# A change to a kernel

A Trainium2 kernel in raw Bass. Each change is traced through the code before it is run; then its result is given, and at the end why.

## The inputs

The reference program's inputs, by name, type and shape:

~~~text
L0_attn_a_x: float32 [2, 1024, 128]
L0_attn_a_W_qk: float32 [128, 2048]
L0_attn_a_W_out: float32 [1024, 128]
L0_attn_b_W_in: float32 [128, 512]
L0_attn_b_b_in: float32 [512]
L0_attn_b_conv_w: float32 [256, 3]
L0_attn_b_conv_b: float32 [256]
L0_attn_b_W_dt: float32 [256, 64]
L0_attn_b_b_dt: float32 [64]
L0_attn_b_W_B: float32 [256, 64]
L0_attn_b_b_B: float32 [64]
L0_attn_b_W_C: float32 [256, 64]
L0_attn_b_b_C: float32 [64]
L0_attn_b_W_si: float32 [64, 256]
L0_attn_b_b_si: float32 [256]
L0_attn_b_D: float32 [256]
L0_attn_b_W_out: float32 [256, 128]
L0_attn_b_b_out: float32 [128]
L0_ffn_gate_w: float32 [128, 16]
L0_ffn_gate_b: float32 [16]
L0_ffn_shared_wg: float32 [128, 64]
L0_ffn_shared_wu: float32 [128, 64]
L0_ffn_shared_wd: float32 [64, 128]
L0_ffn_experts_wg: float32 [16, 128, 64]
L0_ffn_experts_wu: float32 [16, 128, 64]
L0_ffn_experts_wd: float32 [16, 64, 128]
~~~

## The kernel

This version passes the check below. Parts that the changes do not touch are left out, as marked.

~~~python
from contextlib import ExitStack
import concourse.bass as bass
from concourse import mybir
FP32 = mybir.dt.float32
F32R = mybir.dt.float32r
BF16 = mybir.dt.bfloat16
I32 = mybir.dt.int32
ALU = mybir.AluOpType
ACT = mybir.ActivationFunctionType
AX = mybir.AxisListType
P = 128
BATCH, SEQ, D = 2, 1024, 128
TOKENS = BATCH * SEQ
TILES = TOKENS // P
BANK = 512
GROUPS = TOKENS // BANK
PER = BANK // P
EPS = 1e-5
HEADS, DH = 16, 64
PAIRS = HEADS // 2
QT = SEQ // P
BETA = DH ** -0.5
MASKED = -3.0e38
EXPERTS, INTER = 16, 64
STEPS = EXPERTS // 2 + 1
INNER, STATE, TAPS = 256, 64, 3
def wait(eng, sem, value):
    if not isinstance(value, int) or value > 0:
        eng.wait_ge(sem, value)
def bcast(ap, n):
    return ap.unsqueeze(2).to_broadcast([ap.shape[0], ap.shape[1], n])
class Scope:
    def __init__(self, nc, tag):
        self.nc, self.tag, self.stack = nc, tag, ExitStack()
    def __enter__(self):
        self.stack.__enter__()
        return self
    def __exit__(self, *a):
        return self.stack.__exit__(*a)
    def sb(self, name, shape, dt=FP32):
        return self.stack.enter_context(self.nc.sbuf_tensor(f"{self.tag}_{name}", shape, dt))
    def ps(self, name, n=1):
        banks = [self.stack.enter_context(self.nc.psum_tensor(f"{self.tag}_{name}{i}", [P, BANK], FP32))
                 for i in range(n)]
        return banks if n > 1 else banks[0]
    def sem(self, name):
        return self.stack.enter_context(self.nc.semaphore(f"{self.tag}_{name}"))
def layernorm_transposed(nc, s, k, load, banks, xn, sq, sync_first, vector_first, gpsimd_work):
    EARLY = GROUPS // BATCH
# ... lines 50 to 60 left out
    def grp(t, n):
        return t[:, n * PER:(n + 1) * PER, :]
    def cols(t, n):
        return t[:, n * PER:(n + 1) * PER]
    def turn(pe, n):
        pe.wait_ge(normed, n + 1)
        for j in range(PER):
            last = pe.transpose(tp[n][:, j * P:(j + 1) * P], xn[:, n * PER + j, :], k.ident[:, :])
        last.then_inc(transposed, 1)
    def high_part(act, n):
        act.wait_ge(transposed, n + 1)
        act.activation(k.xhi[:, n * BANK:(n + 1) * BANK], tp[n][:, :], ACT.Copy).then_inc(high, 1)
    def low_part(dve, n):
        dve.wait_ge(high, n + 1)
        c = slice(n * BANK, (n + 1) * BANK)
        dve.tensor_tensor(k.xlo[:, c], tp[n][:, :], k.xhi[:, c].bitcast(FP32), ALU.subtract).then_inc(low, 1)
    with nc.Block() as block:
        @block.sync
        def _(sp):
            load(sp, x_loaded)
            sync_first(sp)
        @block.gpsimd
        def _(pool):
            gpsimd_work(pool)
        @block.vector
        def _(dve):
            vector_first(dve)
            for n in range(GROUPS):
                dve.wait_ge(x_loaded[n], 16)
                dve.reduce_sum(cols(tot, n), grp(k.x, n), AX.X).then_inc(summed, 1)
            dve.wait_ge(summed, GROUPS)
            dve.tensor_scalar(mean[:, :], tot[:, :], 1.0 / D, None, ALU.mult).then_inc(meaned, 1)
# ... lines 93 to 96 left out
            for n in range(GROUPS):
                dve.wait_ge(squared, n + 1)
                dve.reduce_sum(cols(tot, n), grp(sq, n), AX.X).then_inc(summed, 1)
            dve.wait_ge(summed, 2 * GROUPS)
            dve.tensor_scalar(var[:, :], tot[:, :], 1.0 / D, EPS, ALU.mult, ALU.add).then_inc(varied, 1)
            dve.wait_ge(rooted, 1)
            dve.reciprocal(rstd[:, :], sd[:, :]).then_inc(inverted, 1)
# ... lines 104 to 110 left out
        def _(act):
            for n in range(GROUPS):
                act.wait_ge(centred, n + 1)
                act.activation(grp(sq, n), grp(xn, n), ACT.Square).then_inc(squared, 1)
            act.wait_ge(varied, 1)
            act.activation(sd[:, :], var[:, :], ACT.Sqrt).then_inc(rooted, 1)
            for n in range(EARLY):
                high_part(act, n)
        @block.tensor
        def _(pe):
            for n in range(EARLY):
                turn(pe, n)
    def later(piece):
        def issue(eng):
            for n in range(EARLY, GROUPS):
                piece(eng, n)
        return issue
    return later(turn), later(high_part), later(low_part), low
HALF = QT // 2
UNITS = PAIRS * BATCH
SLOTS = [[(0, 0, 4)], [(1, 1, 4), (3, 3, 4)], [(2, 2, 4), (6, 6, 8)], [(0, 4, 8)], [(1, 4, 8)], [(2, 4, 8)],
         [(3, 4, 8)], [(4, 4, 8)], [(5, 5, 8), (7, 7, 8)]]
NSLOT = len(SLOTS)
MAX_FILLS = [[(0, 0, 1, 0), (1, 0, 2, P)], [(3, 0, 4, 0)], [(2, 0, 3, 0)], [(4, 0, 4, 0)], [(5, 0, 4, 0)],
             [(6, 4, 7, 0)], [(6, 0, 4, 0)], [(7, 0, 4, 0)], [(4, 4, 5, 0), (5, 4, 6, P)], [(7, 4, 8, 0)]]
NMAX = len(MAX_FILLS)
BURSTS = [[(0, 0), (1, 0), (2, 0), (1, 1)], [(3, 0), (2, 1)], [(4, 0)], [(5, 0), (6, 0)], [(7, 0), (8, 0), (8, 1)]]
NBURST = len(BURSTS)
ROUNDS = [[("S", 0)], [("S", 1), ("M", 0), ("S", 2), ("M", 1)], [("S", 3), ("M", 2), ("S", 4), ("M", 3), ("M", 4)],
          [("S", 5), ("M", 5), ("S", 6), ("M", 6), ("M", 7)], [("M", 8), ("S", 7), ("M", 9), ("S", 8)]]
FIRST_OF_HALF = {0: 0, 1: 1}
BURST_OF = [max(r for r, b in enumerate(BURSTS) if any(s == slot for s, _ in b)) for slot in range(NSLOT)]
SUM_NEEDS = [1, 0, 1, 2, 4, 2, 5, 6, 7, 8, 8]
NSUM = len(SUM_NEEDS)
HALF_SUMS = [4, NSUM]
SUMMED_AT = [1, 2, 5, 4, 4, 6, 7, 8, 10]
def ring_uses():
    uses = [("K", 0, 0), ("Q", 0, 0), ("T", 0, 0)] + [("M", 0, m) for m in range(NMAX)] + [("K", 1, 0)]
    for unit in range(UNITS):
        more = unit + 1 < UNITS
        for r, row in enumerate(ROUNDS):
            if r == 0 and more:
                uses.append(("T", unit + 1, 0))
            uses += [(what, unit if what == "S" else unit + 1, n) for what, n in row if what == "S" or more]
            if r == 0 and more:
                uses.append(("Q", unit + 1, 0))
# ... lines 157 to 159 left out
def attention(nc, k, w_qk, load_x, load_w_out):
    uses = ring_uses()
    number = {use: i for i, use in enumerate(uses)}
    with Scope(nc, "at") as s:
        def two(name, dt=F32R):
            return [s.sb(f"{name}{u}", [P, SEQ], dt) for u in range(2)]
        qh, ql, kh, kl, m_rows = two("qh"), two("ql"), two("kh"), two("kl"), two("m_rows")
        probs = s.sb("probs", [P, 2, NSLOT * BANK])
        sums = k.x[:, :, :].rearrange("p t d -> p (t d)").rearrange("p (l q) -> p l q", l=2)
        k_nat = [s.sb(f"k_nat{u}", [P, QT, P]) for u in range(3)]
        k_t = k.room[:, 0:SEQ]
        w_raw = s.sb("w_raw", [P, 2, P])
        w_hi = [s.sb(f"w_hi{i}", [P, 2, P], F32R) for i in range(2)]
        w_lo = [s.sb(f"w_lo{i}", [P, 2, P], F32R) for i in range(2)]
        inv = [s.sb(f"inv{h}", [P, BANK]) for h in range(2)]
        half_max = s.sb("half_max", [P, 2, QT, 2])
        row_max = s.sb("row_max", [P, 2, DH])
        neg_pick = s.sb("neg_pick", [P, QT])
        ones_r = s.sb("ones_r", [P, P], F32R)
        ones = s.sb("ones", [P, DH])
        eye2, mask2 = s.sb("eye2", [P, 2, P], BF16), s.sb("mask2", [P, 2, P], BF16)
        ring = [s.stack.enter_context(nc.psum_tensor(f"at_ring{i}", [P, 2, BANK], FP32)) for i in range(3)]
        out_ps, misc = s.ps("out"), s.ps("misc")
        consts, cleared = s.sem("consts"), s.sem("cleared")
        w_loaded, w_split = s.sem("w_loaded"), s.sem("w_split")
        proj_ready, hi_done, lo_done, kt_done = s.sem("proj_ready"), s.sem("hi_done"), s.sem("lo_done"), s.sem("kt_done")
        knat_ps_ready, knat_done = s.sem("knat_ps_ready"), s.sem("knat_done")
        max_ready, max_taken, row_max_done = s.sem("max_ready"), s.sem("max_taken"), s.sem("row_max_done")
        rows_ps_ready, rows_done = s.sem("rows_ps_ready"), s.sem("rows_done")
        scores_ready, exp_done, av_done, summed = s.sem("scores_ready"), s.sem("exp_done"), s.sem("av_done"), s.sem("summed_up")
        den_ready, ln_done, inv_done, out_used = s.sem("den_ready"), s.sem("ln_done"), s.sem("inv_done"), s.sem("out_used")
        wq_view = w_qk.rearrange("d (a c) -> d a c", a=2)
        def rows(l):
            return slice(DH * l, DH * l + DH)
        def pair(what, unit, n=0):
            return ring[number[(what, unit, n)] % 3]
        def pair_free(pe, what, unit, n=0):
            at = number[(what, unit, n)] - 3
            if at < 0:
                return
            before, u, m = uses[at]
            if before == "S":
                pe.wait_ge(exp_done, NSLOT * u + m + 1)
            if before == "M":
                pe.wait_ge(max_taken, NMAX * u + m + 1)
            if before == "K":
                pe.wait_ge(hi_done, 2 * u + 1)
            if before == "Q":
                pe.wait_ge(lo_done, 2 * u + 2)
            if before == "T":
                pe.wait_ge(knat_done, u + 1)
        def at_slot(slot, seg=0):
            return slot * BANK + P * sum(b - a for _, a, b in SLOTS[slot][:seg])
        def part(slot, seg, a, b):
            at = at_slot(slot, seg) - P * SLOTS[slot][seg][1]
            return probs[:, :, at + a * P:at + b * P]
        def load_w(sp, p):
            wait(sp, w_split, 2 * p)
            sp.dma_start(w_raw[:, :, :], wq_view[:, :, p * P:(p + 1) * P]).then_inc(w_loaded, 16)
        def split_w(pool, p):
            pool.wait_ge(w_loaded, 16 * (p + 1))
            wait(pool, proj_ready, 4 * (p - 1))
            pool.tensor_copy(w_hi[p % 2][:, :, :], w_raw[:, :, :]).then_inc(w_split, 1)
            pool.wait_ge(w_split, 2 * p + 1)
            pool.tensor_tensor(w_lo[p % 2][:, :, :], w_raw[:, :, :], w_hi[p % 2][:, :, :].bitcast(FP32),
                               ALU.subtract).then_inc(w_split, 1)
        def set_up(pool):
            split_w(pool, 0)
            pool.memset(eye2[:, :, :], 0.0).then_inc(consts, 1)
            pool.memset(mask2[:, :, :], 0.0).then_inc(consts, 1)
            pool.memset(neg_pick[:, :], 0.0).then_inc(consts, 1)
            pool.wait_ge(consts, 3)
            for l in range(2):
                pool.affine_select(out=eye2[rows(l), :, :], in_=eye2[rows(l), :, :], compare_op=ALU.not_equal, fill=1.0,
                                   base=0, pattern=[[DH, 2], [-1, P]], channel_multiplier=1).then_inc(consts, 1)
                pool.affine_select(out=mask2[rows(l), :, :], in_=mask2[rows(l), :, :], compare_op=ALU.is_ge, fill=MASKED,
                                   base=0, pattern=[[DH, 2], [-1, P]], channel_multiplier=1).then_inc(consts, 1)
                pool.affine_select(out=neg_pick[rows(l), :], in_=neg_pick[rows(l), :], compare_op=ALU.not_equal, fill=-1.0,
                                   base=0, pattern=[[-1, QT]], channel_multiplier=1).then_inc(consts, 1)
        def clear(dve):
            dve.memset(ones_r[:, :].bitcast(FP32), 1.0).then_inc(cleared, 1)
            dve.memset(ones[:, :], 1.0).then_inc(cleared, 1)
            dve.memset(row_max[:, :, :], 0.0).then_inc(cleared, 1)
            dve.memset(half_max[:, :, :, :], MASKED).then_inc(cleared, 1)
        room = [k.attn_t[:, i * TOKENS:(i + 1) * TOKENS].rearrange("p (t d) -> p t d", t=TILES) for i in range(2)]
        turn_rest, high_rest, low_rest, x_low = layernorm_transposed(
            nc, s, k, load_x, [out_ps, misc, ring[2][:, 0, :], ring[2][:, 1, :]], room[0], room[1],
            lambda sp: load_w(sp, 0), clear, set_up)
        with nc.Block() as block:
            @block.sync
            def _(sp):
                for p in range(1, PAIRS):
                    load_w(sp, p)
                sp.wait_ge(knat_ps_ready, UNITS)
                sp.wait_ge(lo_done, 2 * UNITS - 1)
                load_w_out(sp)
            @block.gpsimd
            def _(pool):
                def add_up(unit, n):
# ... lines 259 to 263 left out
                    wait(pool, summed, NSUM * unit + n)
                    def add(a, b, left, right):
                        return pool.tensor_tensor(sums[:, :, a * P:b * P], left, right, ALU.add)
                    def more(a, b, slot, seg):
                        return add(a, b, sums[:, :, a * P:b * P], part(slot, seg, a, b))
                    if n == 0:
                        done = add(1, 4, part(0, 0, 1, 4), part(1, 0, 1, 4))
                    elif n == 1:
                        done = pool.tensor_copy(sums[:, :, 0:P], part(0, 0, 0, 1))
# ... lines 273 to 276 left out
                    elif n == 4:
                        done = add(4, 8, part(3, 0, 4, 8), part(4, 0, 4, 8))
                    elif n == 5:
                        done = more(6, 8, 2, 1)
# ... lines 281 to 297 left out
            def _(act):
                def keys_high(unit):
                    act.wait_ge(proj_ready, 2 * unit + 1)
                    if unit:
                        act.wait_ge(knat_ps_ready, unit)
                        act.wait_ge(lo_done, 2 * unit - 1)
                    bank = pair("K", unit)[:, :, :].rearrange("p h c -> p (h c)")
                    act.activation(k_t, bank, ACT.Copy).then_inc(kt_done, 1)
                    act.activation(kh[unit % 2][:, :], bank, ACT.Copy).then_inc(hi_done, 1)
                def queries_high(unit):
                    act.wait_ge(proj_ready, 2 * unit + 2)
                    bank = pair("Q", unit)[:, :, :].rearrange("p h c -> p (h c)")
                    act.activation(qh[unit % 2][:, :], bank, ACT.Copy).then_inc(hi_done, 1)
                def natural_keys(unit):
                    act.wait_ge(knat_ps_ready, unit + 1)
                    for l in range(2):
                        last = act.activation(k_nat[unit % 3][:, :, rows(l)],
                                              pair("T", unit)[:, l, :].rearrange("p (t c) -> p t c", t=QT), ACT.Copy)
                    last.then_inc(knat_done, 1)
                def invert(g, half):
                    n = 2 * g + half
                    act.wait_ge(den_ready, 2 * n + 2)
                    wait(act, out_used, n - 1)
                    act.activation(inv[half][:, :], misc[:, :], ACT.Ln).then_inc(ln_done, 1)
                    act.wait_ge(ln_done, n + 1)
                    act.activation(inv[half][:, :], inv[half][:, :], ACT.Exp, scale=-1.0).then_inc(inv_done, 1)
                def exponentials(unit, slot):
                    act.wait_ge(scores_ready, 2 * (NSLOT * unit + slot) + 2)
                    if unit:
                        act.wait_ge(av_done, 2 * (NBURST * (unit - 1) + BURST_OF[slot]) + 2)
                        act.wait_ge(summed, NSUM * (unit - 1) + SUMMED_AT[slot] + 1)
                    act.activation(probs[:, :, slot * BANK:(slot + 1) * BANK], pair("S", unit, slot)[:, :, :], ACT.Exp,
                                   scale=BETA).then_inc(exp_done, 1)
                act.preload_act_table_set("natural_log_exp_and_others")
                keys_high(0)
# ... lines 333 to 352 left out
                invert(UNITS - 1, 1)
            @block.vector
            def _(dve):
                def keys_low(unit):
                    dve.wait_ge(hi_done, 2 * unit + 1)
                    dve.tensor_tensor(kl[unit % 2][:, :], k_t, kh[unit % 2][:, :].bitcast(FP32), ALU.subtract)\
                       .then_inc(lo_done, 1)
                def queries_low(unit):
                    dve.wait_ge(hi_done, 2 * unit + 2)
                    bank = pair("Q", unit)[:, :, :].rearrange("p h c -> p (h c)")
                    dve.tensor_tensor(ql[unit % 2][:, :], bank, qh[unit % 2][:, :].bitcast(FP32), ALU.subtract)\
                       .then_inc(lo_done, 1)
                def maxima(unit, m):
                    dve.wait_ge(max_ready, 2 * (NMAX * unit + m) + 2)
                    for i, a, b, at in MAX_FILLS[m]:
                        last = dve.reduce_max(half_max[:, :, i, int(a > 0)], pair("M", unit, m)[:, :, at:at + (b - a) * P],
                                              AX.X)
                    last.then_inc(max_taken, 1)
                def join_maxima(unit):
                    dve.wait_ge(max_taken, NMAX * (unit + 1))
                    wait(dve, rows_ps_ready, 2 * unit)
                    dve.reduce_max(row_max[:, :, 0:QT], half_max[:, :, :, :], AX.X).then_inc(row_max_done, 1)
                def max_rows(unit):
                    dve.wait_ge(rows_ps_ready, 2 * unit + 2)
                    dve.tensor_tensor(m_rows[unit % 2][:, :].rearrange("r (i q) -> r i q", i=QT),
                                      misc[:, 0:P].unsqueeze(1).to_broadcast([P, QT, P]), bcast(neg_pick[:, :], P), ALU.mult)\
                       .then_inc(rows_done, 1)
                def scale_out(g, half):
                    dve.wait_ge(inv_done, 2 * g + half + 1)
                    dve.wait_ge(av_done, 2 * (NBURST * g + (NBURST if half else 1)))
                    at = (g // BATCH) * TOKENS + (g % BATCH) * SEQ + half * BANK
                    dve.tensor_tensor(k.attn_t[:, at:at + BANK], out_ps[:, :], inv[half][:, :], ALU.mult)\
                       .then_inc(out_used, 1)
                keys_low(0)
                queries_low(0)
                low_rest(dve)
                for m in range(NMAX):
                    maxima(0, m)
                join_maxima(0)
                keys_low(1)
                dve.wait_ge(consts, 9)
                for unit in range(UNITS):
                    more = unit + 1 < UNITS
                    for r, row in enumerate(ROUNDS):
                        if r == 0:
                            if unit == 0:
                                max_rows(0)
                            if unit:
                                scale_out(unit - 1, 0)
                            if more:
                                queries_low(unit + 1)
                        for what, m in row:
                            if what == "M" and more:
                                maxima(unit + 1, m)
                        if r == NBURST - 1:
                            if more:
# ... lines 409 to 418 left out
            def _(pe):
                def project(unit, what):
                    p, a = unit // 2, int(what == "K")
                    pe.wait_ge(w_split, 2 * p + 2)
                    pair_free(pe, what, unit)
                    for half in range(2):
                        at = (unit % BATCH) * SEQ + half * BANK
                        c, out = slice(at, at + BANK), pair(what, unit)[:, half, :]
                        pe.matmul(out, w_hi[p % 2][:, a, :], k.xhi[:, c], start=True, stop=False)
                        pe.matmul(out, w_hi[p % 2][:, a, :], k.xlo[:, c], start=False, stop=False)
                        last = pe.matmul(out, w_lo[p % 2][:, a, :], k.xhi[:, c], start=False, stop=True)
                    last.then_inc(proj_ready, 1)
                def turn_keys(unit):
                    pe.wait_ge(kt_done, unit + 1)
                    pair_free(pe, "T", unit)
                    for j in range(QT):
                        for l in range(2):
                            last = pe.transpose(pair("T", unit)[:, l, j * DH:(j + 1) * DH], k_t[rows(l), j * P:(j + 1) * P],
                                                k.ident[rows(l), rows(l)])
                    last.then_inc(knat_ps_ready, 1)
                def max_scores(unit, m):
                    u, out = unit % 2, pair("M", unit, m)
                    pe.wait_ge(hi_done, 2 * unit + 2)
                    pair_free(pe, "M", unit, m)
                    for i, a, b, at in MAX_FILLS[m]:
                        diag = b == i + 1
                        for l in range(2):
                            last = pe.matmul(out[:, l, at:at + (b - a) * P], qh[u][rows(l), i * P:(i + 1) * P],
                                             kh[u][rows(l), a * P:b * P], start=True, stop=not diag)
                            if not diag and (i, a, b, at) == MAX_FILLS[m][-1]:
                                last.then_inc(max_ready, 1)
                        for h in range(2 if diag else 0):
                            o = at + (i - a) * P
                            for l in range(2):
                                last = pe.matmul(out[:, l, o:o + P], eye2[rows(l), h, :], mask2[rows(l), h, :],
                                                 start=False, stop=h == 1)
                                if h == 1 and (i, a, b, at) == MAX_FILLS[m][-1]:
                                    last.then_inc(max_ready, 1)
                def turn_max(unit):
                    pe.wait_ge(row_max_done, unit + 1)
                    wait(pe, ln_done, 2 * unit - 1)
                    for l in range(2):
                        pe.matmul(misc[rows(l), 0:P], row_max[:, l, :], k.ident[:, :], start=True, stop=True)\
                          .then_inc(rows_ps_ready, 1)
                def scores(unit, slot):
                    u, out = unit % 2, pair("S", unit, slot)
                    if slot == 0:
                        pe.wait_ge(rows_done, unit + 1)
                        pe.wait_ge(lo_done, 2 * unit + 2)
                    pair_free(pe, "S", unit, slot)
                    for seg, (j, a, b) in enumerate(SLOTS[slot]):
                        q, keys, o = slice(a * P, b * P), slice(j * P, (j + 1) * P), at_slot(slot, seg) - slot * BANK
                        to = [out[:, l, o:o + (b - a) * P] for l in range(2)]
                        for l in range(2):
                            pe.matmul(to[l], kh[u][rows(l), keys], qh[u][rows(l), q], start=True, stop=False)
                        for l in range(2):
                            pe.matmul(to[l], kh[u][rows(l), keys], ql[u][rows(l), q], start=False, stop=False)
                        for l in range(2):
                            pe.matmul(to[l], kl[u][rows(l), keys], qh[u][rows(l), q], start=False, stop=False)
                        for h in range(2 if a == j else 0):
                            for l in range(2):
                                pe.matmul(to[l][:, 0:P], mask2[rows(l), h, :], eye2[rows(l), h, :], start=False, stop=False)
                        for l in range(2):
                            last = pe.matmul(to[l], ones_r[rows(l), :], m_rows[u][rows(l), q], start=False, stop=True)
                            if seg + 1 == len(SLOTS[slot]):
                                last.then_inc(scores_ready, 1)
                def outputs(g, r):
# ... lines 486 to 488 left out
                    if r == 1:
                        pe.wait_ge(out_used, 2 * g + 1)
                    pe.wait_ge(exp_done, NSLOT * g + max(slot for slot, _ in BURSTS[r]) + 1)
                    for slot, seg in BURSTS[r]:
                        j, a, b = SLOTS[slot][seg]
                        o = (a % HALF) * P
                        for l in range(2):
                            at = at_slot(slot, seg)
                            last = pe.matmul(out_ps[rows(l), o:o + (b - a) * P], k_nat[g % 3][:, j, rows(l)],
                                             probs[:, l, at:at + (b - a) * P], start=(j == 0),
                                             stop=((slot, seg) == BURSTS[r][-1] and r in (0, NBURST - 1)))
                            if (slot, seg) == BURSTS[r][-1]:
                                last.then_inc(av_done, 1)
                def denominators(g, half):
                    pe.wait_ge(summed, NSUM * g + HALF_SUMS[half])
                    if half:
                        pe.wait_ge(rows_done, min(g + 2, UNITS))
                    wait(pe, ln_done, 2 * g + half)
                    for l in range(2):
                        pe.matmul(misc[rows(l), :], ones[:, :], sums[:, l, half * BANK:(half + 1) * BANK],
                                  start=True, stop=True).then_inc(den_ready, 1)
                project(0, "K")
                project(0, "Q")
                turn_rest(pe)
                pe.wait_ge(x_low, GROUPS)
                turn_keys(0)
                pe.wait_ge(consts, 9)
                pe.wait_ge(cleared, 4)
                for m in range(NMAX):
                    max_scores(0, m)
                project(1, "K")
                for unit in range(UNITS + 1):
                    more = unit + 1 < UNITS
                    for r, row in enumerate(ROUNDS):
                        if r == 0 and unit < UNITS:
                            turn_max(unit)
                        if unit:
                            outputs(unit - 1, r)
                        if r == 1 and unit:
                            denominators(unit - 1, 1)
                        if unit == UNITS:
                            continue
# ... lines 531 to 543 left out
RING = 2
BUFS = 3
LAST = STEPS - 1
NSTEPS = STEPS * GROUPS
PREPARE = dict(centre=-21, square=-19, variance=-18, root=-16, norm=-16, residual=-15, turn=-14, high=-13,
               low=-13, logits=-10, sigmoid=-9, natural=-8, route1=-8, route2=-7, route3=-6, turn_w=-3,
               w_high=-2, w_low=-3)
FINISH = dict(add_up=0, centre=2, square=4, variance=5, root=6, norm=6, turn=7, high=8, low=8)
SOURCE_TILES = [[-23, -22.8, -22.6, -22.4], [-20, -19, -18, -17], [-13, -10, -9, -8.7], [-6.4, -6.3, -6.2, -2.5]]
SOURCE_ADDED = [-22, -12.5, -8.5, -1.3]
ORDER = ["source", "add_up", "sigmoid"] + [p for p in PREPARE if p != "sigmoid"]
def agenda(pieces, with_finish, tiles=False):
    found = []
    for n in range(GROUPS):
        for piece in pieces:
            if piece == "source":
                found += [(at, piece, n, t) for t, at in enumerate(SOURCE_TILES[n])] if tiles else \
                    [(SOURCE_ADDED[n], piece, n, 0)]
            if piece in PREPARE:
# ... lines 563 to 569 left out
class GroupNorm:
    def __init__(self, s, tag):
        self.xc, self.sq, self.xn = [s.sb(f"{tag}_{n}", [P, PER, D]) for n in ("xc", "sq", "xn")]
        self.tot, self.mean, self.tot2, self.var, self.sd, self.rstd = [
            s.sb(f"{tag}_{n}", [P, PER]) for n in ("tot", "mean", "tot2", "var", "sd", "rstd")]
        self.small, self.centred, self.squared, self.varied, self.rooted, self.normed, self.turned, \
            self.high, self.low = [s.sem(f"{tag}_{n}") for n in (
                "small", "centred", "squared", "varied", "rooted", "normed", "turned", "high", "low")]
    def centre(self, dve, n, x):
        dve.reduce_sum(self.tot[:, :], x, AX.X).then_inc(self.small, 1)
        dve.wait_ge(self.small, 4 * n + 1)
        dve.tensor_scalar(self.mean[:, :], self.tot[:, :], 1.0 / D, None, ALU.mult).then_inc(self.small, 1)
        dve.wait_ge(self.small, 4 * n + 2)
        dve.tensor_tensor(self.xc[:, :, :], x, bcast(self.mean[:, :], D), ALU.subtract).then_inc(self.centred, 1)
    def variance(self, dve, n):
        dve.wait_ge(self.squared, n + 1)
        dve.reduce_sum(self.tot2[:, :], self.sq[:, :, :], AX.X).then_inc(self.small, 1)
        dve.wait_ge(self.small, 4 * n + 3)
        dve.tensor_scalar(self.var[:, :], self.tot2[:, :], 1.0 / D, EPS, ALU.mult, ALU.add).then_inc(self.varied, 1)
    def norm(self, dve, n):
        dve.wait_ge(self.rooted, n + 1)
        dve.reciprocal(self.rstd[:, :], self.sd[:, :]).then_inc(self.small, 1)
        dve.wait_ge(self.small, 4 * n + 4)
        wait(dve, self.turned, n)
        dve.tensor_tensor(self.xn[:, :, :], self.xc[:, :, :], bcast(self.rstd[:, :], D), ALU.mult)\
           .then_inc(self.normed, 1)
    def low_part(self, dve, n, lo, hi, bank):
        dve.wait_ge(self.high, n + 1)
        dve.tensor_tensor(lo, bank[:, :], hi.bitcast(FP32), ALU.subtract).then_inc(self.low, 1)
    def square(self, act, n):
        act.wait_ge(self.centred, n + 1)
        act.activation(self.sq[:, :, :], self.xc[:, :, :], ACT.Square).then_inc(self.squared, 1)
    def root(self, act, n):
        act.wait_ge(self.varied, n + 1)
        act.activation(self.sd[:, :], self.var[:, :], ACT.Sqrt).then_inc(self.rooted, 1)
    def high_part(self, act, n, hi, bank):
        act.wait_ge(self.turned, n + 1)
        act.activation(hi, bank[:, :], ACT.Copy).then_inc(self.high, 1)
    def turn(self, pe, n, bank, ident):
        pe.wait_ge(self.normed, n + 1)
        for t in range(PER):
            last = pe.transpose(bank[:, t * P:(t + 1) * P], self.xn[:, t, :], ident[:, :])
        last.then_inc(self.turned, 1)
def mixture(nc, tag, k, f, source, source_ready=None, load_x=None, weights=None, next_norm=False, store=None, ahead_of=None):
    with Scope(nc, tag) as s:
        g_ps, u_ps, wb_ps, acc, misc = s.ps("g", RING), s.ps("u", RING), s.ps("wb"), s.ps("acc"), s.ps("misc", 2)
# ... lines 616 to 626 left out
        before, after = GroupNorm(s, "before"), GroupNorm(s, "after") if next_norm else None
# ... lines 628 to 643 left out
        def grp(t, n):
            return t[:, n * PER:(n + 1) * PER, :]
        def cols(n):
            return slice(n * BANK, (n + 1) * BANK)
        def ahead(g):
            return g < NSTEPS and g % STEPS < LAST
        def interleave(pieces, emit, step, tiles=False):
            todo = agenda(pieces, next_norm, tiles)
            for g in range(-1, NSTEPS):
                if g >= 0:
                    step(g)
                while todo and todo[0][0] <= g:
                    emit(*todo.pop(0)[1:])
                if g == -1:
                    step(None)
            step(NSTEPS)
            for item in todo:
                emit(*item[1:])
        with nc.Block() as block:
            @block.tensor
            def _(pe):
                def up(out, hi, lo, st, n):
                    wh = hi[:, 2 * st:2 * st + 2, :].rearrange("p e i -> p (e i)")
                    wl = lo[:, 2 * st:2 * st + 2, :].rearrange("p e i -> p (e i)")
                    pe.matmul(out[:, :], wh, k.xhi[:, cols(n)], start=True, stop=False)
                    pe.matmul(out[:, :], wh, k.xlo[:, cols(n)], start=False, stop=False)
                    return pe.matmul(out[:, :], wl, k.xhi[:, cols(n)], start=False, stop=True)
                def down(g):
                    n, st = divmod(g, STEPS)
                    pe.wait_ge(hid_ready, g + 1)
                    if st == 0:
                        wait(pe, acc_used, n)
                    for t in range(PER):
                        last = pe.matmul(acc[:, t * P:(t + 1) * P], hid[g % BUFS][:, t * P:(t + 1) * P],
                                         f.wd[:, st, :], start=(st == 0 and t == 0), stop=(st == LAST),
                                         skip_group_check=True)
                    last.then_inc(down_done, 1)
                def spread(g):
                    n, st = divmod(g, STEPS)
                    if st == 0:
                        pe.wait_ge(wt_low, n + 1)
                    wait(pe, wb_copied, LAST * n + st)
                    pe.matmul(wb_ps[:, :], f.sel[:, st, :], f.wt[:, cols(n)],
                              start=True, stop=True).then_inc(wb_ready, 1)
                def step(g):
                    if g is None:
# ... lines 690 to 759 left out
                def copy_weights(g):
                    n, st = divmod(g, STEPS)
                    act.wait_ge(wb_ready, LAST * n + st + 1)
                    wait(act, weighted, LAST * n + st - 1)
                    act.activation(wb[(LAST * n + st) % 2][:, :], wb_ps[:, :], ACT.Copy).then_inc(wb_copied, 1)
                def step(g):
                    if g is None or g == NSTEPS:
                        return
                    if g == 0:
                        copy_weights(0)
                    act.wait_ge(g_ready, g + 1)
                    wait(act, hid_ready, g - BUFS + 1)
                    act.activation(gate[g % BUFS][:, :], g_ps[g % RING][:, :], ACT.Silu).then_inc(gated, 1)
                    if ahead(g + 1):
                        copy_weights(g + 1)
# ... lines 775 to 810 left out
            def _(dve):
                count = [0]
                def then(ins):
                    count[0] += 1
                    ins.then_inc(route_step, 1)
                    dve.wait_ge(route_step, count[0])
                def largest(x, v, i, one):
                    then(dve.reduce_max(v[:, :], x[:, :, :], AX.X))
                    then(dve.tensor_tensor(eq[:, :, :], x[:, :, :], bcast(v[:, :], EXPERTS), ALU.is_equal))
                    then(dve.scalar_tensor_tensor(out=key[:, :, :], in0=eq[:, :, :], scalar=-100.0,
                                                  in1=f.iota[:, :, :], op0=ALU.mult, op1=ALU.add))
                    then(dve.tensor_reduce(i[:, :], key[:, :, :], AX.X, ALU.min))
                    then(dve.tensor_tensor(one[:, :, :], key[:, :, :], bcast(i[:, :], EXPERTS), ALU.is_equal))
# ... lines 824 to 836 left out
                def emit(piece, n, kind):
# ... lines 838 to 880 left out
                    elif piece == "route3":
# ... lines 882 to 887 left out
                        wait(dve, wt_ready, n)
                        dve.tensor_tensor(w[:, :, :], w1[:, :, :], w2[:, :, :], ALU.add).then_inc(w_ready, 1)
                    elif piece == "w_low":
                        dve.wait_ge(wt_high, n + 1)
                        dve.tensor_tensor(f.wt[32:32 + EXPERTS, cols(n)], misc[1][0:EXPERTS, :],
                                          f.wt[0:EXPERTS, cols(n)].bitcast(FP32), ALU.subtract).then_inc(wt_low, 1)
                    elif piece == "add_up":
                        dve.wait_ge(down_done, STEPS * (n + 1))
                        dve.wait_ge(summed, n + 1)
                        dve.tensor_tensor(grp(k.x, n), grp(k.xr, n),
                                          acc[:, :].rearrange("p (t d) -> p t d", t=PER), ALU.add).then_inc(acc_used, 1)
                interleave(("source", "centre", "variance", "norm", "low", "route1", "route2", "route3", "w_low", "add_up"),
                           emit, step)
            @block.gpsimd
            def _(pool):
# ... lines 903 to 919 left out
                def step(g):
                    if g is None or g == NSTEPS:
                        return
                    n, st = divmod(g, STEPS)
                    if st < LAST:
                        pool.wait_ge(gated, g + 1)
                        pool.wait_ge(wb_copied, LAST * n + st + 1)
                        wait(pool, hid_ready, g - BUFS + 1)
                        pool.tensor_tensor(prod[g % BUFS][:, :], gate[g % BUFS][:, :],
                                           wb[(LAST * n + st) % 2][:, :], ALU.mult)\
                            .then_inc(weighted, 1)
                def emit(piece, n, kind):
                    wait(pool, summed, n)
                    pool.wait_ge(before.normed, n + 1)
                    pool.tensor_tensor(grp(k.xr, n), grp(k.x, n), before.xn[:, :, :], ALU.add).then_inc(summed, 1)
                interleave(("residual",), emit, step)
            if weights or store is not None:
# ... lines 937 to 958 left out
class StateSpaceWeights:
    def __init__(self, s, ins):
        KT = INNER // P
# ... lines 962 to 973 left out
        def dma(dst, src):
            slow = src.ap[-1][0] != 1
            sp.dma_start(dst, src, allow_slow_non_contiguous=slow).then_inc(self.loaded, 16)
            self.count += 16
        def col(v):
            return v.rearrange("(c p) -> p c", p=P)
# ... lines 980 to 995 left out
    def split_high(self, act):
        act.wait_ge(self.w_in_loaded, 16)
        act.activation(self.w_in_hi[:, :], self.w_in[:, :], ACT.Copy).then_inc(self.split, 1)
    def split_low(self, dve):
        dve.wait_ge(self.split, 1)
        dve.tensor_tensor(self.w_in_lo[:, :], self.w_in[:, :], self.w_in_hi[:, :].bitcast(FP32), ALU.subtract)
def state_space(nc, k, v, z):
    KT = INNER // P
    PAD = TAPS - 1
    SETS = BATCH * KT
    MAIN = 2 * SETS
    GATE_BANKS = 5
    with Scope(nc, "ss") as s:
# ... lines 1009 to 1012 left out
        def room(n):
            used[0] += n
            return k.attn_t[:, used[0] - n:used[0]]
# ... lines 1016 to 1020 left out
        rows = PER * BATCH
# ... lines 1022 to 1031 left out
        si_ready, si_used = s.sem("si_ready"), s.sem("si_used")
        def fill(i):
            gate, i = divmod(i, MAIN)
            h, i = divmod(i, SETS)
            b, c = divmod(i, KT)
            return gate * KT + c, b, h
        def bank(i):
            return i if i < MAIN else 8 - GATE_BANKS + (i - MAIN) % GATE_BANKS
        def tokens(b, h):
            return slice(b * SEQ + h * BANK, b * SEQ + (h + 1) * BANK)
        def on_gpsimd(h, i):
            return h == 0 or i % 2 == 0
        def half(h):
            return slice(h * BANK, (h + 1) * BANK)
        with nc.Block() as block:
            @block.gpsimd
            def _(pool):
# ... lines 1049 to 1056 left out
                each = b_out[:, :].unsqueeze(1).to_broadcast([P, TILES, D])
                pool.tensor_tensor(k.x[:, :, :], k.x[:, :, :], each, ALU.add).then_inc(biased, 1)
                for h in range(2):
                    for i in range(SETS):
                        b, c = divmod(i, KT)
                        pool.wait_ge(conv_used, SETS * h + i + 1)
                        pool.tensor_scalar(z[c][:, tokens(b, h)], xs[c][:, tokens(b, h)], skip[:, c:c + 1],
                                           b_si[:, c:c + 1], ALU.mult, ALU.add).then_inc(skipped, 1)
                for i in range(2 * SETS):
                    h, j = divmod(i, SETS)
# ... lines 1067 to 1071 left out
            def _(pe):
                def project_in(i):
                    m, b, h = fill(i)
                    if i >= MAIN:
                        pe.wait_ge(in_used, bank(i) + 1 if i < MAIN + GATE_BANKS else i - GATE_BANKS + 1)
                    o, c, r = ps[bank(i)][:, :], slice(m * P, (m + 1) * P), tokens(b, h)
                    pe.matmul(o, v.w_in_hi[:, c], k.xhi[:, r], start=True, stop=False)
                    pe.matmul(o, v.w_in_hi[:, c], k.xlo[:, r], start=False, stop=False)
                    pe.matmul(o, v.w_in_lo[:, c], k.xhi[:, r], start=False, stop=True).then_inc(in_ready, 1)
                def states(h):
                    for q, name in enumerate(("dt", "B", "C")):
                        for b in range(BATCH):
                            if q == 0:
                                pe.wait_ge(conv_used, SETS * h + KT * (b + 1))
                            for c in range(KT):
                                last = pe.matmul(ps[3 * h + q][b * STATE:(b + 1) * STATE, :], w_s[name][:, c, :],
                                                 xs[c][:, tokens(b, h)], start=(c == 0), stop=(c == KT - 1))
                        last.then_inc(ssm_ready, 1)
                def turn_y(h):
                    pe.wait_ge(y_done, h + 1)
                    for t in range(PER):
                        at = (h * PER + t) * P
                        last = pe.transpose(ps[6 + h][:, t * P:(t + 1) * P], y[:, at:at + P], k.ident[:, :])
                    last.then_inc(nat_ready, 1)
                def turn_back(h):
                    pe.wait_ge(normed, h + 1)
                    for t in range(PER):
                        last = pe.transpose(ps[6 + h][:, t * P:(t + 1) * P],
                                            y_c[:, h, 2 * t:2 * t + 2, :].rearrange("p b s -> p (b s)"), k.ident[:, :])
                    last.then_inc(yt_ready, 1)
                def project(h, sets):
                    if sets[0] == 0:
                        pe.wait_ge(yt_done, h + 1)
                    for i in sets:
                        b, c = divmod(i, KT)
                        if i >= 3:
                            pe.wait_ge(si_used, SETS * h + i - 2)
                        r = slice(b * STATE, (b + 1) * STATE)
                        pe.matmul(ps[3 * h + i % 3][:, :], w_si[r, c * P:(c + 1) * P], yt[r, half(h)],
                                  start=True, stop=True).then_inc(si_ready, 1)
                for i in range(MAIN + GATE_BANKS):
                    project_in(i)
# ... lines 1114 to 1127 left out
                def use(i):
                    m, b, h = fill(i)
                    act.wait_ge(in_ready, i + 1)
                    dst = xm[m][:, b, PAD + h * BANK:PAD + (h + 1) * BANK] if m < KT else sg[m - KT][:, tokens(b, h)]
                    act.activation(dst, ps[bank(i)][:, :], ACT.Identity if m < KT else ACT.Sigmoid,
                                   bias=b_in[:, m:m + 1]).then_inc(in_used, 1)
                def silu(h):
                    for i in range(SETS):
                        b, c = divmod(i, KT)
                        act.wait_ge(conv_done, SETS * h + i + 1)
                        act.activation(xs[c][:, tokens(b, h)], cv[h][:, i, :], ACT.Silu, bias=conv_b[:, c:c + 1])\
                           .then_inc(conv_used, 1)
                def gates(h):
                    act.wait_ge(ssm_ready, 3 * h + 1)
                    act.activation(dt_t[:, half(h)], ps[3 * h][:, :], ACT.Sigmoid, bias=b_s["dt"][:, :])\
                       .then_inc(dt_done, 1)
                def square(h):
                    act.wait_ge(centred, h + 1)
                    act.activation(y_sq[:, h, :, :], y_c[:, h, :, :], ACT.Square).then_inc(squared, 1)
                def root(h):
                    act.wait_ge(varied, h + 1)
                    act.activation(sd[:, h, :], var[:, h, :], ACT.Sqrt).then_inc(rooted, 1)
                def copy(h):
                    act.wait_ge(yt_ready, h + 1)
                    act.activation(yt[:, half(h)], ps[6 + h][:, :], ACT.Copy).then_inc(yt_done, 1)
# ... lines 1153 to 1169 left out
            def _(dve):
                count = [0]
                def then(ins):
                    count[0] += 1
                    ins.then_inc(link, 1)
                    dve.wait_ge(link, count[0])
# ... lines 1176 to 1189 left out
                def scan(h):
                    r = half(h)
                    dve.wait_ge(dt_done, h + 1)
                    dve.tensor_scalar(decay[:, r], dt_t[:, r], -1.0, 1.0, ALU.mult, ALU.add)
                    dve.wait_ge(ssm_ready, 3 * h + 2)
                    then(dve.scalar_tensor_tensor(out=drive[:, r], in0=ps[3 * h + 1][:, :], scalar=b_s["B"][:, :],
                                                  in1=dt_t[:, r], op0=ALU.add, op1=ALU.mult))
                    first = 0.0 if h == 0 else state[:, BANK - 1:BANK]
                    then(dve.tensor_tensor_scan(state[:, r], decay[:, r], drive[:, r], first, ALU.mult, ALU.add))
                    dve.wait_ge(ssm_ready, 3 * h + 3)
                    dve.scalar_tensor_tensor(out=y[:, r], in0=ps[3 * h + 2][:, :], scalar=b_s["C"][:, :],
                                             in1=state[:, r], op0=ALU.add, op1=ALU.mult).then_inc(y_done, 1)
                def centre(h):
                    dve.wait_ge(nat_ready, h + 1)
                    then(dve.tensor_copy(y_nat[:, h, :, :], ps[6 + h][:, :].rearrange("p (t s) -> p t s", s=STATE)))
                    then(dve.reduce_sum(st1[:, h, :], y_nat[:, h, :, :], AX.X))
                    then(dve.tensor_scalar(mean[:, h, :], st1[:, h, :], 1.0 / STATE, None, ALU.mult))
                    dve.tensor_tensor(y_c[:, h, :, :], y_nat[:, h, :, :], bcast(mean[:, h, :], STATE), ALU.subtract)\
                       .then_inc(centred, 1)
                def variance(h):
                    dve.wait_ge(squared, h + 1)
                    then(dve.reduce_sum(st2[:, h, :], y_sq[:, h, :, :], AX.X))
                    dve.tensor_scalar(var[:, h, :], st2[:, h, :], 1.0 / STATE, EPS, ALU.mult, ALU.add)\
                       .then_inc(varied, 1)
                def norm(h):
                    dve.wait_ge(rooted, h + 1)
                    then(dve.reciprocal(rstd[:, h, :], sd[:, h, :]))
                    dve.tensor_tensor(y_c[:, h, :, :], y_c[:, h, :, :], bcast(rstd[:, h, :], STATE), ALU.mult)\
                       .then_inc(normed, 1)
                def close(h, i):
                    b, c = divmod(i, KT)
                    r = tokens(b, h)
                    dve.wait_ge(si_ready, SETS * h + i + 1)
                    dve.wait_ge(skipped, SETS * h + i + 1)
                    dve.tensor_tensor(z[c][:, r], z[c][:, r], ps[3 * h + i % 3][:, :], ALU.add).then_inc(si_used, 1)
                    if not on_gpsimd(h, i):
                        dve.wait_ge(si_used, SETS * h + i + 1)
                        dve.tensor_tensor(z[c][:, r], z[c][:, r], sg[c][:, r], ALU.mult)
# ... lines 1228 to 1250 left out
    def pick(prefix):
        return {n[len(prefix):]: a for n, a in ins.items() if n.startswith(prefix)}
# ... lines 1253 to 1261 left out
            def _(pool):
                pool.memset(k.ident[:, :], 0.0).then_inc(ident_made, 1)
                pool.wait_ge(ident_made, 1)
                pool.affine_select(out=k.ident[:, :], in_=k.ident[:, :], compare_op=ALU.not_equal, fill=1.0,
                                   base=0, pattern=[[-1, P]], channel_multiplier=1)
        def load_x(sp, sems):
            for n in range(GROUPS):
                sp.dma_start(k.x[:, n * PER:(n + 1) * PER, :], x_view[:, n * PER:(n + 1) * PER, :])\
                  .then_inc(sems[n], 16)
# ... lines 1271 to 1274 left out
            def load_w_out(sp):
                sp.dma_start(k.room[:, :].rearrange("r (p n) -> r p n", p=PAIRS),
                             ins["attn_a_W_out"].rearrange("(p r) n -> r p n", r=P)).then_inc(w_out_loaded, 16)
# ... lines 1278 to 1280 left out
def rest(nc, k, r, ins, pick, load_x, w_out_loaded, out_view):
    KT = INNER // P
    k.xr = r.sb("xr", [P, TILES, D])
    f = Box()
    shape = [P, EXPERTS + 2, INTER]
# ... lines 1286 to 1296 left out
        def attention_out(pe, tile, out):
            for p in range(PAIRS):
                last = pe.matmul(out, k.attn_t[:, p * TOKENS + tile * P:p * TOKENS + (tile + 1) * P], w_out[:, p, :],
                                 start=(p == 0), stop=(p == PAIRS - 1))
            return last
# ... lines 1302 to 1306 left out
        def ssm_out(pe, tile, out):
            for c in range(KT):
                last = pe.matmul(out, z[c][:, tile * P:(tile + 1) * P], ssm.w_out[:, c, :],
                                 start=(c == 0), stop=(c == KT - 1))
            return last
        mixture(nc, "m2", k, f, ssm_out, store=out_view)
def kernel(**inputs):
# ... lines 1314 to 1318 left out
    for name, a in inputs.items():
        a = np.ascontiguousarray(a)
        arrays[f"in_{name}"] = a
        ins[name[len("L0_"):]] = nc.dram_tensor(f"in_{name}", a.shape, mybir.dt.from_np(a.dtype),
                                                kind="ExternalInput").ap()
    out = nc.dram_tensor("out", (BATCH, SEQ, D), FP32, kind="ExternalOutput").ap()
# ... lines 1325 to 1328 left out
~~~

## The check

Each version is built for the chip and then run in the instruction-level simulator with its race detector on. The run must end, and the outputs must be finite and agree with the reference within bounds. A version can fail by a data race, a semaphore race, a deadlock, NaN or inf, wrong values, a read of memory that it has not written, or a refusal by the build. The simulator fills memory that was never written with NaN and refuses most reads of bytes that still belong to an earlier tile.

## Change 1, to the kernel above

~~~diff
--- before.py
+++ after.py
@@ -178,6 +178,7 @@
         ones_r = s.sb("ones_r", [P, P], F32R)
         ones = s.sb("ones", [P, DH])
         eye2, mask2 = s.sb("eye2", [P, 2, P], BF16), s.sb("mask2", [P, 2, P], BF16)
+        after_query = s.sb("after_query", [P, BANK])
         ring = [s.stack.enter_context(nc.psum_tensor(f"at_ring{i}", [P, 2, BANK], FP32)) for i in range(3)]
         out_ps, misc = s.ps("out"), s.ps("misc")
         consts, cleared = s.sem("consts"), s.sem("cleared")
@@ -228,7 +229,11 @@
             pool.memset(eye2[:, :, :], 0.0).then_inc(consts, 1)
             pool.memset(mask2[:, :, :], 0.0).then_inc(consts, 1)
             pool.memset(neg_pick[:, :], 0.0).then_inc(consts, 1)
-            pool.wait_ge(consts, 3)
+            pool.memset(after_query[:, :], 0.0).then_inc(consts, 1)
+            pool.wait_ge(consts, 4)
+            pool.affine_select(out=after_query[:, BANK - P:BANK], in_=after_query[:, BANK - P:BANK], compare_op=ALU.is_ge,
+                               fill=MASKED, base=0, pattern=[[-1, P]], channel_multiplier=1).then_inc(consts, 1)
+            pool.wait_ge(consts, 5)
             for l in range(2):
                 pool.affine_select(out=eye2[rows(l), :, :], in_=eye2[rows(l), :, :], compare_op=ALU.not_equal, fill=1.0,
                                    base=0, pattern=[[DH, 2], [-1, P]], channel_multiplier=1).then_inc(consts, 1)
@@ -365,8 +370,16 @@
                 def maxima(unit, m):
                     dve.wait_ge(max_ready, 2 * (NMAX * unit + m) + 2)
                     for i, a, b, at in MAX_FILLS[m]:
-                        last = dve.reduce_max(half_max[:, :, i, int(a > 0)], pair("M", unit, m)[:, :, at:at + (b - a) * P],
-                                              AX.X)
+                        w, out = (b - a) * P, int(a > 0)
+                        if b <= i:
+                            last = dve.reduce_max(half_max[:, :, i, out], pair("M", unit, m)[:, :, at:at + w], AX.X)
+                            continue
+                        for l in range(2):
+                            sums_ps = pair("M", unit, m)[:, l, at:at + w]
+                            last = dve.tensor_tensor_reduce(
+                                out=sums_ps, in0=sums_ps, in1=after_query[:, BANK - w:BANK],
+                                scale=1.0, scalar=MASKED, op0=ALU.add, op1=ALU.max,
+                                accum_out=half_max[:, l, i, out:out + 1])
                     last.then_inc(max_taken, 1)
                 def join_maxima(unit):
                     dve.wait_ge(max_taken, NMAX * (unit + 1))
@@ -386,11 +399,11 @@
                 keys_low(0)
                 queries_low(0)
                 low_rest(dve)
+                dve.wait_ge(consts, 11)
                 for m in range(NMAX):
                     maxima(0, m)
                 join_maxima(0)
                 keys_low(1)
-                dve.wait_ge(consts, 9)
                 for unit in range(UNITS):
                     more = unit + 1 < UNITS
                     for r, row in enumerate(ROUNDS):
@@ -441,19 +454,11 @@
                     pe.wait_ge(hi_done, 2 * unit + 2)
                     pair_free(pe, "M", unit, m)
                     for i, a, b, at in MAX_FILLS[m]:
-                        diag = b == i + 1
                         for l in range(2):
                             last = pe.matmul(out[:, l, at:at + (b - a) * P], qh[u][rows(l), i * P:(i + 1) * P],
-                                             kh[u][rows(l), a * P:b * P], start=True, stop=not diag)
-                            if not diag and (i, a, b, at) == MAX_FILLS[m][-1]:
+                                             kh[u][rows(l), a * P:b * P], start=True, stop=True)
+                            if (i, a, b, at) == MAX_FILLS[m][-1]:
                                 last.then_inc(max_ready, 1)
-                        for h in range(2 if diag else 0):
-                            o = at + (i - a) * P
-                            for l in range(2):
-                                last = pe.matmul(out[:, l, o:o + P], eye2[rows(l), h, :], mask2[rows(l), h, :],
-                                                 start=False, stop=h == 1)
-                                if h == 1 and (i, a, b, at) == MAX_FILLS[m][-1]:
-                                    last.then_inc(max_ready, 1)
                 def turn_max(unit):
                     pe.wait_ge(row_max_done, unit + 1)
                     wait(pe, ln_done, 2 * unit - 1)
@@ -512,7 +517,7 @@
                 turn_rest(pe)
                 pe.wait_ge(x_low, GROUPS)
                 turn_keys(0)
-                pe.wait_ge(consts, 9)
+                pe.wait_ge(consts, 11)
                 pe.wait_ge(cleared, 4)
                 for m in range(NMAX):
                     max_scores(0, m)
~~~

### Trace

1. The diff, hunk by hunk.
   - Hunk 1 adds `after_query`, SBUF [128, 512] fp32, 2 KiB per partition.
   - Hunk 2 (gpsimd `set_up`) adds a memset and an `affine_select` on its columns 384..511. The `consts` waits become 4 and 5.
   - Hunk 3 (vector `maxima`) keeps `reduce_max` for fills with `b <= i`. For the rest it issues one `tensor_tensor_reduce` per l, in place on a ring bank, with `accum_out` in `half_max`.
   - Hunk 4 moves the vector wait on `consts` ahead of the first `maxima`, at 11.
   - Hunk 5 (tensor `max_scores`) drops the mask matmuls and sets `stop=True` everywhere.
   - Hunk 6 raises the tensor wait on `consts` from 9 to 11.

2. Space. The printed attention buffers come to 40 KiB for the ten [P, SEQ] tiles, 36 for `probs`, 12 for `k_nat`, 5 for the weights, 4 for `inv` and under 3 of small ones, so about 100 KiB. Views of `k.x`, `k.attn_t`, `k.room`, `k.xhi` and `k.xlo` imply about 92 KiB more. The declarations of `k` are left out, so no exact total can be formed. The Trainium skill's SBUF page gives about 208 KiB usable, and about 194 leaves more than 10 KiB. No fault is visible.

3. Counts on `consts`. Memsets of eye2, mask2, neg_pick and after_query give 1..4. `pool.wait_ge(consts, 4)` therefore requires all four. The new select gives 5, and `pool.wait_ge(consts, 5)` follows it before any further increment. The loop over l adds three selects twice: 5 + 6 = 11. Can a wait be met by the wrong subset? At 4, only four increments have been issued; at 5, only five; 11 is the total. Each threshold needs every increment issued before it. The printed consumers both say 11, and the old 9 was 3 + 6, so the counts agree.

4. Ordering between Q7 cores. The Trainium skill's GPSIMD page warns that consecutive Pool instructions are not a barrier between the cores. The new select reads what the memset wrote, and the wait at 4 lies between them. The other selects touch other buffers. The wait at 5 does no harm.

5. Contents of `after_query`. The select tests `p - c >= 0` with c in 0..127 of the last block, keeps 0.0 there, and fills -3.0e38 where c > p. Columns 0..383 stay 0.0. Partition p is the query within block i, because `qh` block i is the stationary operand, and the column is the key. The removed pair gave `eye2` (queries) times `mask2` (keys), with `mask2` filled where c > p + 64h. Over both h that is the same rule: key after query. Signs and orientation match.

6. Alignment for each fill that takes the new branch.
   - (0,0,1,0): w=128, mask columns 384..511, diagonal block 0.
   - (1,0,2,128): w=256, columns 256..511; the last 128 belong to block 1, the diagonal.
   - (3,0,4,0): w=512, columns 0..511, last block 3.
   - (2,0,3,0): w=384, last block 2.
   - (6,4,7,0): w=384, last block 6.
   - (4,4,5,0) and (5,4,6,128): w=128 and 256, last blocks 4 and 5.
   - (7,4,8,0): w=512, last block 7.

   The others, (4,0,4), (5,0,4), (6,0,4) and (7,0,4), have b <= i and lie wholly in the past. Every non-past fill has b = i+1, so right alignment always puts the triangle on the diagonal.

7. Operand legality. `sums_ps` is a [128, w] fp32 slice of one PSUM bank, `in1` is SBUF fp32 of equal width, and the output is fp32 in PSUM. The PSUM page allows VectorE fp32 writes there and at most one tensor input from PSUM; there is exactly one. Only one tensor input is in SBUF, so the different-quadrant hang does not arise. `accum_out` is `half_max[:, l, i, out:out+1]`, shape [128, 1], in SBUF. Input and output coincide element for element; with a PSUM operand the 2-port mode is excluded, so its split order cannot spoil the overlap.

8. Numbers. Score plus -3.0e38 stays above the fp32 limit of about -3.4e38, so no infinity arises; scale 1.0 changes nothing. Every row has its diagonal key unmasked, so the max is a real score. The start value MASKED cannot win. The (i, 1) entries of i < 4 keep the `clear` value, as before. Is each accumulator slot written once per unit? i=0..3 use (i,0); i=4..7 use (i,0) from the past fill and (i,1) from the diagonal one. No slot is shared.

9. `max_ready`. In fill 0, only the last tuple's two matmuls increment: +2. Fill 1 gives +2, and fill 9 gives +2. The vector wait is `2 * (NMAX * unit + m) + 2`: 2 for (0,0), 20 for (0,9), 22 for (1,0). Counts match. TensorE matmuls complete in program order per the tensor-engine page, so the two increments also cover the earlier tuple.

10. PSUM groups. Each l has its own bank of the ring pair. In fills 0 and 8 the second tuple's `start=True` clears the bits of the same bank after the first tuple finished; bits go but data stays, and no later matmul accumulates there. Nothing is lost by dropping the mask matmuls.

11. Release of the bank. The vector engine now writes the bank as well as reading it. Could the next ring user's matmul overtake that write? `pair_free` waits `max_taken` at `NMAX * u + m + 1`, and the increment sits on the final instruction of the fill. The vector queue is strict FIFO, and the DRAIN section says the next op, if held, does not start until the pipe empties, so the l=0 write precedes the l=1 completion. The next matmul uses `start=True`, so the added mask cannot leak into it.

12. `half_max` to `join_maxima`. The read follows `dve.wait_ge(max_taken, NMAX * (unit + 1))`, which is the semaphore the page demands for a same-engine read after write. The accumulator output is part of the instruction that carries the increment, or of one before it in the queue.

13. Remaining readers. `neg_pick` in `max_rows` lost its late wait at 9, but the wait at 11 now comes earlier in the same queue. `eye2` and `mask2` in `scores` remain covered by the tensor wait at 11. No cycle appears: `set_up` runs in the earlier Block and depends on `w_loaded`, not on this one.

14. Weighing. The riskiest access is the in-place PSUM write by `tensor_tensor_reduce`, closed by `last.then_inc(max_taken, 1)` against `pe.wait_ge(max_taken, NMAX * u + m + 1)`. Mask placement and counts agree throughout. What remains is some doubt about the builder's treatment of this instruction. The forecast is a pass.

Verdict before the run: it passes the check (chance of passing: 85 in 100).

### Result

The version passed the check. It also gave the right result on a Trainium2 chip.

## Why change 1 passed

A near version failed with a data race:

~~~text
RaceCondition: Single-core race (core 0)
WRITE(at_unread) without proper synchronization with prior op WRITE(at_unread) which is DVE instruction #30, but this WRITE is only synchronized with DVE instructions through #29.
[cut]
~~~

From that version to this one:

~~~diff
--- before.py
+++ after.py
@@ -179,5 +179,5 @@
         ones = s.sb("ones", [P, DH])
         eye2, mask2 = s.sb("eye2", [P, 2, P], BF16), s.sb("mask2", [P, 2, P], BF16)
-        after_query, unread = s.sb("after_query", [P, BANK]), s.sb("unread", [P, BANK], BF16)
+        after_query = s.sb("after_query", [P, BANK])
         ring = [s.stack.enter_context(nc.psum_tensor(f"at_ring{i}", [P, 2, BANK], FP32)) for i in range(3)]
         out_ps, misc = s.ps("out"), s.ps("misc")
@@ -376,6 +376,7 @@
                             continue
                         for l in range(2):
+                            sums_ps = pair("M", unit, m)[:, l, at:at + w]
                             last = dve.tensor_tensor_reduce(
-                                out=unread[:, 0:w], in0=pair("M", unit, m)[:, l, at:at + w], in1=after_query[:, BANK - w:BANK],
+                                out=sums_ps, in0=sums_ps, in1=after_query[:, BANK - w:BANK],
                                 scale=1.0, scalar=MASKED, op0=ALU.add, op1=ALU.max,
                                 accum_out=half_max[:, l, i, out:out + 1])
~~~

The change could most easily have broken where `tensor_tensor_reduce` must put its full-width result, which nothing needs. Here it goes back over its own input: `sums_ps = pair("M", unit, m)[:, l, at:at + w]` serves as `out` and `in0`. The two instructions for l = 0 and l = 1 therefore write different banks of the ring pair, and tuples of one fill write different columns. No two Vector instructions within a fill write the same bytes.

Reuse of the bank is ordered: `last.then_inc(max_taken, 1)` sits on the fill's last instruction, and the tensor queue passes `pe.wait_ge(max_taken, NMAX * u + m + 1)` before it writes that ring pair again.

The near version sent every result to `unread[:, 0:w]`, one SBUF buffer starting at column 0 for each l, tuple and fill. Its message names `WRITE(at_unread)` against a prior `WRITE(at_unread)` by DVE instruction #30, synchronized only through #29: two writes on the same engine, the second not synchronized with the first. The rule, from the message, is that the checker does not take queue order on the Vector engine as ordering two writes of the same bytes. Which two calls collided is not printed; likely neighbouring l calls.

The trace in hindsight. The forecast was right. Steps 7 and 11 decided it: the in-place operand is legal, and the bank's release is tied to `max_taken`. Step 11 did not ask whether two writes by the new instructions overlap, the one hazard that the near version shows; its reliance on FIFO order and the pipe emptying is not what the checker accepts for overlapping writes. The DRAIN section that it cites also says that this flush is not a data-visibility fence, which step 11 left out. Here the writes within a fill are disjoint.

The sums of step 2 hold: 40 + 36 + 12 + 5 + 4 + about 2.4 KiB of small buffers is about 99.4 KiB without `after_query`, and its 2 KiB and the 92 KiB of `k` bring that to about 194 KiB. The result settles the doubts about space, build acceptance and the same-engine accumulator writes.

To carry over. When a Vector instruction gains an output that nobody reads, check that successive instructions do not write it to the same bytes without a semaphore wait or an explicit drain between them; queue order alone did not satisfy the race detector here.
